# A change to a kernel

A Trainium2 kernel in raw Bass. Each change is traced through the code before it is run; then its result is given, and at the end why.

## The inputs

The reference program's inputs, by name, type and shape:

~~~text
x: float32 [1, 512, 512]
ctx_1024: float32 [1, 8192, 512]
itok_BxS_0_4095: int32 [1, 512]
itok_BxS2_1_4095: int32 [1, 8192]
L0_xattn_W_q: float32 [512, 512]
L0_xattn_b_q: float32 [512]
L0_xattn_W_kv: float32 [512, 1024]
L0_xattn_b_kv: float32 [1024]
L0_xattn_W_o: float32 [512, 512]
L0_xattn_b_o: float32 [512]
L0_attn_w_qkv: float32 [512, 1536]
L0_attn_w_o: float32 [512, 512]
L0_attn_log_scale: float32 [16]
L0_ffn_router_w: float32 [32, 512]
L0_ffn_router_bias: float32 [32]
L0_ffn_gate_w: float32 [32, 128, 512]
L0_ffn_up_w: float32 [32, 128, 512]
L0_ffn_down_w: float32 [32, 512, 128]
L0_ffn_sgate_w: float32 [512, 512]
L0_ffn_sup_w: float32 [512, 512]
L0_ffn_sdown_w: float32 [512, 512]
~~~

## The kernel

This version passes the check below. Parts that the changes do not touch are left out, as marked.

~~~python
import math
from contextlib import ExitStack
import concourse.bass as bass
from concourse import mybir
F32 = mybir.dt.float32
F32R = mybir.dt.float32r
I32 = mybir.dt.int32
ALU = mybir.AluOpType
ACT = mybir.ActivationFunctionType
AX = mybir.AxisListType.X
T = 512
D = 512
NKEY = 8192
NCH = 16
NE = 36
SCALE = 1.0 / math.sqrt(32.0)
EPS = 1e-5
MAGIC = 12582912.0
INV2PI = 0.15915494309189535
P2A = 6.28125
P2B = 0.0019350051879882812
P2C = 3.019915981956753e-07
HALF_PI = 1.5707963267948966
NEG = -1.0e30
class Engine:
    def __init__(self, e, sem):
        self.e, self.sem, self.n, self.seen = e, sem, 0, {}
    def wait(self, *marks):
        for m in marks:
            if m is None:
                continue
            if isinstance(m, list):
                self.wait(*m)
                continue
            sem, value = m
            if self.seen.get(id(sem), 0) < value:
                self.e.wait_ge(sem, value)
                self.seen[id(sem)] = value
    def sig(self, ins):
        self.n += 1
        ins.then_inc(self.sem, 1)
        return (self.sem, self.n)
    def last(self):
        return (self.sem, self.n) if self.n else None
class Lane:
    def __init__(self, sem):
        self.sem, self.n = sem, 0
    def dma(self, q, out, in_):
        out, in_ = (a.bitcast(F32) if a.dtype == F32R else a for a in (out, in_))
        q.e.dma_start(out, in_).then_inc(self.sem, 16)
        self.n += 16
        return (self.sem, self.n)
def build(nc, A, out):
    top = ExitStack()
    with top:
        def sem(name):
            return top.enter_context(nc.semaphore(name))
        PE = Engine(nc.tensor, sem("pe_done"))
        DV = Engine(nc.vector, sem("dve_done"))
        AC = Engine(nc.scalar, sem("act_done"))
        PL = Engine(nc.gpsimd, sem("pool_done"))
        SP = Engine(nc.sync, sem("sp_done"))
        lanes = []
        def lane(name):
            lanes.append(Lane(sem(name)))
            return lanes[-1]
        def stack():
            st = ExitStack()
            def sb(name, shape, dt=F32):
                return st.enter_context(nc.sbuf_tensor(name, shape, dt))
            return st, sb
        def barrier(but=()):
            marks = [x.last() for x in (PE, DV, AC, PL)] + [(l.sem, l.n) for l in lanes if l.n and l not in but]
            for x in (PE, DV, AC, PL, SP):
                x.wait(marks)
        def split(src, hi, lo, ready, free=None, lo_engine=None):
            AC.wait(ready, free)
            m = AC.sig(nc.scalar.copy(hi, src))
            x = lo_engine or DV
            x.wait(ready, free, m)
            return x.sig(x.e.tensor_tensor(lo, src, hi.bitcast(F32), ALU.subtract))
        def mm3(o, lh, ll, rh, rl, nk, first=True, last=True, between=None):
            for k in range(nk):
                nc.tensor.matmul(o, lh(k), rh(k), start=first and k == 0, stop=False)
                nc.tensor.matmul(o, lh(k), rl(k), start=False, stop=False)
                ins = nc.tensor.matmul(o, ll(k), rh(k), start=False, stop=last and k == nk - 1)
                if between and k < nk - 1:
                    between()
            return ins
        kscr = nc.dram_tensor("kscr", (4, NCH, 2, 128, 512), F32, kind="Internal").ap()
        vscr = nc.dram_tensor("vscr", (NCH, 128, 4, 512), F32, kind="Internal").ap()
        cscr = nc.dram_tensor("cscr", (8, 2, 2, 16, 2, 512), F32, kind="Internal").ap()
        qscr = nc.dram_tensor("qscr", (4, 128, 4, 512), F32, kind="Internal").ap()
        wscr = nc.dram_tensor("wscr", (NE, 512), F32, kind="Internal").ap()
        PS = top.enter_context(nc.psum_tensor("PS", [128, 8, 512], F32))
        base, sbp = stack()
        ident = sbp("ident", [128, 128])
        cst = sbp("cst", [128, 48])
        ones = sbp("ones", [128, 32])
        X = sbp("X", [128, 4, 512])
# ... lines 101 to 105 left out
        l_c = lane("l_const")
        l_a = lane("l_a")
        l_b = lane("l_b")
        l_w = lane("l_w")
        t_const = l_c.dma(SP, ident[:, :], A["c_ident"])
        t_const = l_c.dma(SP, cst[:, :], A["cst"])
        t_x = l_a.dma(SP, X[:, :, :], A["x"].rearrange("o (t p) d -> p (o t) d", p=128))
# ... lines 113 to 115 left out
        def layernorm_T(src, xn, hT, lT, ready, free=None):
            DV.wait(ready)
            for t in range(4):
                m = DV.sig(nc.vector.bn_stats(st6[:, t, :], src[:, t, :]))
            DV.wait(m)
            for t in range(4):
                m = DV.sig(nc.vector.bn_aggr(mv[:, t, :], st6[:, t, :]))
            AC.wait(m, t_eps)
            m = AC.sig(nc.scalar.activation(rstd[:, :], mv[:, :, 1], ACT.Sqrt, bias=epst[:, 0:1]))
            DV.wait(m)
            m = DV.sig(nc.vector.reciprocal(rstd[:, :], rstd[:, :]))
            DV.wait(m, free)
            norm = []
            for t in range(4):
                norm.append(DV.sig(nc.vector.tensor_scalar(xn[:, t, :], src[:, t, :], mv[:, t, 0:1], rstd[:, t:t + 1],
                                                           ALU.subtract, ALU.mult)))
            return transpose_split(lambda t, c: xn[:, t, c * 128:(c + 1) * 128], hT, lT, norm, free)
        def transpose_split(blk, hT, lT, ready, free=None):
            PE.wait(ready, t_const, free)
            tr = []
            for c in range(4):
                for t in range(4):
                    ins = nc.tensor.transpose(PS[:, c, t * 128:(t + 1) * 128], blk(t, c), ident[:, :])
                tr.append(PE.sig(ins))
            done = []
            for c in range(4):
                done.append(split(PS[:, c, :], hT[:, c, :], lT[:, c, :], tr[c], free))
            return done
        cross, sbc = stack()
        nm = sbc("nm", [128, 16, 4])
# ... lines 146 to 151 left out
        Qbd = sb1("Qbd", [128, 16, 512], F32R)
        def write_parts(q, ln, parts, first=0):
            for i, p_ in enumerate(parts):
                m_ = ln.dma(q, qscr[first + i], p_[:, :, :])
            return m_
        def stack_rows(q, ln, dst, which):
            for i, w_ in enumerate(which):
                m_ = ln.dma(q, dst[32 * i:32 * i + 32, :, :],
                            qscr[w_].rearrange("(p h) g n -> p (h g n)", h=4))
            return m_
# ... lines 162 to 169 left out
        red = sb0("red", [128, 1536])
# ... lines 171 to 201 left out
        t_q = layernorm_T(X, xn, xh, xl, t_x)
        DV.wait(tp, t_const)
        m = DV.sig(nc.vector.tensor_copy(ang[:, :], posi[:, :]))
        DV.wait(m)
# ... lines 206 to 219 left out
        ev = []
        for g in range(4):
# ... lines 222 to 227 left out
            ev.append(AC.sig(nc.scalar.activation(wq[:, g, :], PS[:, 4 + g, :], ACT.Identity, bias=cst[:, 8 + g:9 + g])))
        def swap(q, ln, dst, src):
            ln.dma(q, dst[0:64, :, :], src[64:128, :, :])
            return ln.dma(q, dst[64:128, :, :], src[0:64, :, :])
        SP.wait(ev, t_q)
        t_sw = swap(SP, l_b, xn, wq)
        cosq, sinq = cs3[:, 0, 1024:1536], cs3[:, 2, 1024:1536]
        DV.wait(ev, t_cs, t_sgn, t_sw)
        for g in range(4):
            a = DV.sig(nc.vector.tensor_tensor(wq[:, g, :], wq[:, g, :], cosq, ALU.mult))
# ... lines 238 to 242 left out
        for hd in range(4):
# ... lines 244 to 246 left out
        l_q = lane("l_q")
# ... lines 248 to 270 left out
        def load_y(c):
            if c < NCH:
                SP.wait(yhm.get(c - 1), ylm.get(c - 1))
                yin[c] = l_y.dma(SP, y[0][:, :, :], A["y"][c].rearrange("p (k n) -> p k n", k=4))
        def load_cs(c):
            if c < NCH:
                SP.wait(rope_done.get(c - 2))
                csm[c] = l_cs[c % 2].dma(SP, cs[c % 2][:, :, :],
                                         cscr[c // 2, c % 2].rearrange("s f t n -> (s f) (t n)")
                                         .rearrange("(p r) m -> p r m", r=1).to_broadcast([32, 4, 1024]))
        def split_y(c):
            if c >= NCH:
                return
            AC.wait(yin[c], k_use.get(c - 2))
            yhm[c] = AC.sig(nc.scalar.copy(yh[c % 2][:, :, :], y[0][:, :, :]))
            PL.wait(yin[c], k_use.get(c - 2), yhm[c])
            ylm[c] = PL.sig(nc.gpsimd.tensor_tensor(yl[c % 2][:, :, :], y[0][:, :, :], yh[c % 2][:, :, :].bitcast(F32),
                                                    ALU.subtract))
# ... lines 289 to 308 left out
        for c in range(NCH + 1):
            todo = [(c - 1, i) for i in range(32)] if c >= 1 else []
            kev, ropes = [], []
            if c < NCH:
# ... lines 313 to 315 left out
                for u in range(8):
# ... lines 317 to 319 left out
                    H, L = yh[c % 2], yl[c % 2]
                    def between():
                        if todo:
                            max_last[c - 1] = max_pair(*todo.pop(0))
# ... lines 324 to 335 left out
                    if u < 4:
                        AC.wait(rope_done.get(c - 1))
                        m = AC.sig(nc.scalar.activation(kr[:, u, :], PS[:, 6 + b, :], ACT.Identity,
                                                        bias=cst[:, 12 + u:13 + u]))
                        kev.append(m)
                    else:
                        AC.wait(v_out.get(c - 1))
                        m = AC.sig(nc.scalar.copy(vo[0][:, u - 4, :], PS[:, 6 + b, :]))
                        vlast = m
                    bank[1][b] = m
                    if u == 3:
                        SP.wait(kev)
                        t_sw = swap(SP, l_sw, ks, kr)
                        PL.wait(kev, csm[c])
                        cosb = cs[c % 2][:, 0, :]
                        sinb = cs[c % 2][:, 1, :]
                        PL.wait(t_sw)
                        for g in range(4):
                            a = PL.sig(nc.gpsimd.tensor_tensor(kr[:, g, :], kr[:, g, :], cosb, ALU.mult))
                            b_ = PL.sig(nc.gpsimd.tensor_tensor(ks[:, g, :], ks[:, g, :], sinb, ALU.mult))
                            PL.wait(a, b_)
                            ropes.append(PL.sig(nc.gpsimd.tensor_tensor(kr[:, g, :], kr[:, g, :], ks[:, g, :], ALU.add)))
                    between()
                SP.wait(vlast)
                v_out[c] = l_vo.dma(SP, vscr[c], vo[0][:, :, :])
                AC.wait(max_last.get(c - 2), kh_out.get(c - 2))
                for g in range(4):
                    AC.wait(ropes[g])
                    khm[c, g] = AC.sig(nc.scalar.copy(kh[c % 2][:, g, :], kr[:, g, :]))
                PL.wait(khm[c, 3], kl_out.get(c - 1))
                rope_done[c] = PL.sig(nc.gpsimd.tensor_tensor(kl[:, :, :], kr[:, :, :], kh[c % 2][:, :, :].bitcast(F32),
                                                              ALU.subtract))
# ... lines 368 to 380 left out
        R = [sbc(f"R{i}", [128, 4, 512], F32R) for i in range(4)]
        cs2 = sbc("cs2", [128, 2, 4, 512])
        s2, sb2 = stack()
        Qs = sb2("Qs", [128, 16, 512], F32R)
        nmT = sb2("nmT", [16, 512], F32R)
        kp = [sb2(f"kp{i}", [128, 4, 512], F32R) for i in range(3)]
        vt = [sb2(f"vt{i}", [128, 4, 128]) for i in range(3)]
        P = [sb2(f"P{i}", [128, 4, 512]) for i in range(4)]
        acc = [[sb2(f"acc{g}{i}", [128, 4, 512]) for i in range(2)] for g in range(2)]
        rec = sb2("rec", [128, 512])
        on = [sb2(f"on{i}", [128, 512]) for i in range(2)]
# ... lines 392 to 398 left out
        for qt in range(4):
# ... lines 400 to 405 left out
        NB = 4 * NCH
        kin, vin, qk_use, pv_use = {}, {}, {}, {}
        def load_k(n):
            if n >= NB:
                return
            g, c = n // NCH, n % NCH
            i = n % 3
            SP.wait(pv_use.get(n - 3), qk_use.get(n - 3))
            kin[n] = l_k[i].dma(SP, kp[i][0:64, :, :], kscr[g, c, 0].rearrange("(r p h) n -> r p (h n)", r=1, h=4)
                                .to_broadcast([2, 32, 2048]))
            kin[n] = l_k[i].dma(SP, kp[i][64:96, :, :], kscr[g, c, 1].rearrange("(p h) n -> p (h n)", h=4))
            vin[n] = l_v[i].dma(SP, vt[i][:, :, :], vscr[c][:, :, g * 128:(g + 1) * 128])
# ... lines 418 to 422 left out
        t_wo = l_w.dma(SP, acc[1][0][:, :, :], A["wo_x"].rearrange("(k p) n -> p k n", p=128))
        t_ex = AC.sig(nc.scalar.activation(ex[:, :], cst[:, 4:8], ACT.Exp))
        PL.wait(t_pos, t_ex, t_k1)
        def pool(ins):
            m_ = PL.sig(ins)
            PL.wait(m_)
            return m_
        pool(nc.gpsimd.tensor_scalar(pr2[:, :], n2[:, :], cst[:, 2:3], None, ALU.mult))
# ... lines 431 to 442 left out
        O, DEN = PS[:, 6, :], PS[:, 7, :]
        ofree = dfree = None
        LAG = 2
# ... lines 446 to 448 left out
        final = {}
        def on_pe(kt):
            return kt % 8 == 7
        def denominators(g):
            PE.wait(accm[64 * g + 62], accm[64 * g + 61])
            for i in range(2):
                for hd in range(4):
                    ins = nc.tensor.matmul(PS[32 * hd:32 * hd + 32, 7, :], ones[:, :], acc[g % 2][i][:, hd, :],
                                           start=False, stop=i == 1)
            accfree[g % 2] = final[g] = PE.sig(ins)
        def outputs(g):
            DV.wait(final[g])
            m_ = DV.sig(nc.vector.reciprocal(rec[:, :], DEN))
            DV.wait(m_, onm[g])
            free = m_
            o = on[g % 2]
            m_ = DV.sig(nc.vector.tensor_tensor(o[:, :], o[:, :], rec[:, :], ALU.mult))
            DV.wait(m_)
            m_ = DV.sig(nc.vector.tensor_scalar(o[:, :], o[:, :], cst[:, 16 + g:17 + g], None, ALU.add))
            DV.wait(m_)
            m_ = DV.sig(nc.vector.tensor_copy(R[0][:, g, :], o[:, :]))
            DV.wait(m_)
            return free, DV.sig(nc.vector.tensor_tensor(R[1][:, g, :], o[:, :], R[0][:, g, :].bitcast(F32), ALU.subtract))
        onm, out_done = {}, {}
        for s in range(total + LAG + 4):
            if s < total:
# ... lines 475 to 479 left out
                for pr in range(2):
# ... lines 481 to 488 left out
                    if j == 3:
                        qk_use[n] = m
                    AC.wait(m, Pfree.get(s - 4), accm.get(s - 4))
                    expm[s, pr] = spfree[b] = AC.sig(nc.scalar.activation(
                        P[s % 4][:, 2 * pr:2 * pr + 2, :], PS[:, 2 * b:2 * b + 2, :], ACT.Exp, scale=SCALE))
                if not on_pe(kt):
                    nth = kt - kt // 8
                    a = acc[g % 2][nth % 2]
                    before = [q for q in range(s - 1, s - 5, -1) if q >= 0 and not on_pe(q)][1] if nth >= 2 else None
                    DV.wait(expm[s, 0], expm[s, 1])
                    if nth < 2:
                        DV.wait(accfree[g % 2], t_wos if g == 1 else None)
                        accm[s] = DV.sig(nc.vector.tensor_copy(a[:, :, :], P[s % 4][:, :, :]))
                    else:
                        DV.wait(accm[before])
                        accm[s] = DV.sig(nc.vector.tensor_tensor(a[:, :, :], a[:, :, :], P[s % 4][:, :, :], ALU.add))
                if s == 8:
                    t_wos = split(acc[1][0][:, :, :], R[2][:, :, :], R[3][:, :, :], t_wo, None, PL)
            z = s - LAG
            if 0 <= z < total:
                n, j = z // 4, z % 4
                g, kt = z // 64, z % 64
                PE.wait(vin[n], expm[z, 0], expm[z, 1])
                if kt == 0:
                    PE.wait(ofree)
                for hd in range(4):
                    ins = nc.tensor.matmul(PS[32 * hd:32 * hd + 32, 6, :], vt[n % 3][:, j, 32 * hd:32 * hd + 32],
                                           P[z % 4][:, hd, :], start=kt == 0, stop=kt == 63)
                if kt == 63:
                    m = PE.sig(ins)
                    AC.wait(m)
                    onm[g] = ofree = AC.sig(nc.scalar.copy(on[g % 2][:, :], O))
                if on_pe(kt):
                    if kt == 7:
                        PE.wait(dfree)
                    for hd in range(4):
                        ins = nc.tensor.matmul(PS[32 * hd:32 * hd + 32, 7, :], ones[:, :], P[z % 4][:, hd, :],
                                               start=kt == 7, stop=False)
                Pfree[z] = pv_use[n] = PE.sig(ins) if kt != 63 or on_pe(63) else m
            if z >= 64 and z % 64 == 1:
                denominators(z // 64 - 1)
            if z >= 64 and z % 64 == 2:
                dfree, t_ot = outputs(z // 64 - 1)
        barrier()
        s2.close()
        me, sbe = stack()
        W = [sbe(f"We{i}", [128, 1536]) for i in range(3)]
        l_e = [lane(f"l_e{i}") for i in range(3)]
        sq, sbq = stack()
        V2 = sbq("V2", [128, 4, 512])
        QK = [sbq(f"QK{i}", [128, 16, 512], F32R) for i in range(2)]
        def project(extra):
            done = []
            for qt in range(4):
                PE_m = PE.sig(mm3(PS[:, qt, :], lambda k: R[0][:, k, qt * 128:(qt + 1) * 128],
                                  lambda k: R[1][:, k, qt * 128:(qt + 1) * 128],
                                  lambda k: R[2][:, k, :], lambda k: R[3][:, k, :], 4))
                DV.wait(PE_m)
                m_ = DV.sig(nc.vector.tensor_tensor(X[:, qt, :], X[:, qt, :], PS[:, qt, :], ALU.add))
                if extra is not None:
                    DV.wait(m_)
                    m_ = DV.sig(nc.vector.tensor_tensor(X[:, qt, :], X[:, qt, :], extra, ALU.add))
                done.append(m_)
            return done, PE_m
        sz, sbw = stack()
        bo = W[0][:, 0:512]
        xn2 = sbw("xn2", [128, 4, 512])
        qk = [sbw(f"qk{i}", [128, 4, 512]) for i in range(2)]
        w3 = [qk[0], qk[1], V2]
        w3h = [sbw(f"w3h{i}", [128, 4, 512], F32R) for i in range(2)] + [R[2]]
        w3l = [sbw(f"w3l{i}", [128, 4, 512], F32R) for i in range(2)] + [R[3]]
        qkh = sbw("qkh", [128, 4, 512], F32R)
        qkl = sbw("qkl", [128, 4, 512], F32R)
        t = l_c.dma(SP, bo, A["b_o"].to_broadcast([128, 512]))
        DV.wait(t)
        l_w3 = [lane(f"l_w3{i}") for i in range(3)]
        t_w3 = [l_w3[p_].dma(SP, w3[p_][:, :, :], A["w_qkv"].rearrange("(k p) n -> p k n", p=128)[:, :, p_ * 512:(p_ + 1) * 512])
                for p_ in range(3)]
        t_x, t_used = project(bo)
        SP.wait(t_x)
        AC.wait(t_ang2)
        m = AC.sig(nc.scalar.activation(cs2[:, 0, :, :], cs2[:, 1, :, :], ACT.Abs))
        AC.wait(m, t_eps)
        AC.sig(nc.scalar.activation(cs2[:, 1, :, :], cs2[:, 1, :, :], ACT.Sin))
        t_sin = AC.sig(nc.scalar.activation(cs2[:, 0, :, :], cs2[:, 0, :, :], ACT.Sin, scale=-1.0, bias=hpi[:, 0:1]))
        PL.wait(t_sin)
        t_cs2 = PL.sig(nc.gpsimd.tensor_scalar(cs2[:, 1, :, :], cs2[:, 1, :, :], cst[:, 1:2], None, ALU.mult))
        t_ws = [split(w3[p_][:, :, :], w3h[p_][:, :, :], w3l[p_][:, :, :], t_w3[p_], t_used if p_ == 2 else None, PL)
                for p_ in range(3)]
        t_xT = layernorm_T(X, xn2, R[0], R[1], t_x)
        qks = None
        rot = None
        stacked = []
        l_s = [lane(f"l_s{i}") for i in range(2)]
        for part in range(3):
            PE.wait(t_ws[part], t_xT)
            evs = []
            for u in range(4):
                o = PS[:, 4 + u, :]
                if part:
                    PE.wait(prev[u])
                if part < 2:
                    ins = mm3(o, lambda k: w3h[part][:, k, u * 128:(u + 1) * 128],
                              lambda k: w3l[part][:, k, u * 128:(u + 1) * 128],
                              lambda k: R[0][:, k, :], lambda k: R[1][:, k, :], 4)
                else:
                    ins = mm3(o, lambda k: R[0][:, k, u * 128:(u + 1) * 128], lambda k: R[1][:, k, u * 128:(u + 1) * 128],
                              lambda k: w3h[2][:, k, :], lambda k: w3l[2][:, k, :], 4)
                AC.wait(PE.sig(ins), t_ws[part])
                if part == 0:
                    ins = nc.scalar.mul(qk[0][:, u, :], o, SCALE)
                else:
                    ins = nc.scalar.copy((qk[1] if part == 1 else V2)[:, u, :], o)
                evs.append(AC.sig(ins))
            prev = evs
            if part < 2:
                SP.wait(evs, rot)
                x = qk[part]
                t = swap(SP, l_b, xn2, x)
                PL.wait(evs, t_cs2, t)
                a = PL.sig(nc.gpsimd.tensor_tensor(x[:, :, :], x[:, :, :], cs2[:, 0, :, :], ALU.mult))
                DV.wait(t, t_cs2)
                b = DV.sig(nc.vector.tensor_tensor(xn2[:, :, :], xn2[:, :, :], cs2[:, 1, :, :], ALU.mult))
                DV.wait(a, b)
                rot = DV.sig(nc.vector.tensor_tensor(x[:, :, :], x[:, :, :], xn2[:, :, :], ALU.add))
                m = split(x[:, :, :], qkh[:, :, :], qkl[:, :, :], rot, qks)
                SP.wait(m)
                qks = write_parts(SP, l_q, (qkh, qkl), 2 * part)
                SP.wait(qks)
                t_st = stack_rows(SP, l_s[part], QK[part], (0, 1, 0) if part == 0 else (2, 2, 3))
                stacked.append(t_st)
        for e in range(3):
            l_e[e].dma(SP, W[e][:, :], A["w_e"][e])
        barrier(l_e)
        sz.close()
        s4, sb4 = stack()
        idr = sb4("idr", [128, 128], F32R)
        mkr = sb4("mkr", [128, 128], F32R)
        mask = sb4("mask", [128, 128])
        Pm = [sb4(f"Pm{i}", [128, 2, 512]) for i in range(3)]
        PT = [sb4(f"PT{i}", [128, 4, 128]) for i in range(4)]
        mx = sb4("mx", [128, 64])
        sm = sb4("sm", [128, 4, 16])
        ri = sb4("ri", [128, 4, 16])
        at = sb4("at", [128, 4, 512])
        wo2 = sb4("wo2", [128, 4, 512])
        l_m = lane("l_m")
        t_mask = l_m.dma(SP, mask[:, :], A["c_mask"])
        t_wo = l_w.dma(SP, wo2[:, :, :], A["w_o"].rearrange("(k p) n -> p k n", p=128))
        AC.sig(nc.scalar.copy(idr[:, :], ident[:, :]))
        AC.wait(t_mask)
        t_mkr = AC.sig(nc.scalar.copy(mkr[:, :], mask[:, :]))
        t_wos = split(wo2[:, :, :], R[2][:, :, :], R[3][:, :, :], t_wo, None, PL)
        PE.wait(stacked, t_mkr)
        units = [(qt, hp) for qt in range(4) for hp in range(8)]
        mk = {}
        t_at = []
        nu = len(units)
        for s in range(nu + 3):
            if s < nu:
                qt, hp = units[s]
                w = 128 * (qt + 1)
                b = 2 * (s % 2)
                PE.wait(mk.get(("e", s - 2)))
                for i in range(2):
                    h = 2 * hp + i
                    hx = 4 * (h % 4) + h // 4
                    nc.tensor.matmul(PS[:, b + i, 0:w], QK[0][0:96, hx, qt * 128:(qt + 1) * 128], QK[1][0:96, hx, 0:w],
                                     start=True, stop=False)
                    ins = nc.tensor.matmul(PS[:, b + i, w - 128:w], idr[:, :], mkr[:, :], start=False, stop=True)
                DV.wait(PE.sig(ins))
                m = DV.sig(nc.vector.tensor_reduce(mx[:, 2 * s:2 * s + 2], PS[:, b:b + 2, 0:w], AX, ALU.max, negate=True))
                AC.wait(m, mk.get(("t", s - 3)))
                for i in range(2):
                    h = 2 * hp + i
                    mk["e", s] = AC.sig(nc.scalar.activation(Pm[s % 3][:, i, 0:w], PS[:, b + i, 0:w], ACT.Exp,
                                                             bias=mx[:, 2 * s + i:2 * s + i + 1],
                                                             accum_out=sm[:, qt, h:h + 1]))
            if 2 <= s < nu + 2:
                z = s - 2
                qt, hp = units[z]
                PE.wait(mk["e", z])
                for i in range(2):
                    PE.wait(mk.get(("c", z - 1, i)))
                    for j in range(qt + 1):
                        ins = nc.tensor.transpose(PS[:, 4 + i, j * 128:(j + 1) * 128],
                                                  Pm[z % 3][:, i, j * 128:(j + 1) * 128], ident[:, :])
                    mk["t", z] = PE.sig(ins)
                    x, cp = (AC, nc.scalar.copy) if i else (DV, nc.vector.tensor_copy)
                    x.wait(mk["t", z], mk.get(("v", z - 2)))
                    mk["c", z, i] = x.sig(cp(PT[2 * (z % 2) + i][:, 0:qt + 1, :],
                                             PS[:, 4 + i, 0:128 * (qt + 1)].rearrange("p (j n) -> p j n", n=128)))
            if s >= 3:
                z = s - 3
                qt, hp = units[z]
                for i in range(2):
                    h = 2 * hp + i
                    o = PS[:, 6 + qt % 2, h * 32:(h + 1) * 32]
                    PE.wait(mk["c", z, i])
                    if h == 0 and qt >= 2:
                        PE.wait(t_at[qt - 2])
                    for j in range(qt + 1):
                        ins = nc.tensor.matmul(o, PT[2 * (z % 2) + i][:, j, :], V2[:, j, h * 32:(h + 1) * 32],
                                               start=j == 0, stop=j == qt)
                mk["v", z] = m = PE.sig(ins)
                if hp == 7:
                    DV.wait(m, mk["e", z])
                    m = DV.sig(nc.vector.reciprocal(ri[:, qt, :], sm[:, qt, :]))
                    DV.wait(m)
                    t_at.append(DV.sig(nc.vector.tensor_tensor(
                        at[:, qt, :].rearrange("p (h d) -> p h d", d=32),
                        PS[:, 6 + qt % 2, :].rearrange("p (h d) -> p h d", d=32),
                        ri[:, qt, :].rearrange("p (h o) -> p h o", o=1).to_broadcast([128, 16, 32]), ALU.mult)))
        t = transpose_split(lambda t_, c: at[:, t_, c * 128:(c + 1) * 128], R[0], R[1], t_at, mk["e", nu - 1])
        PE.wait(t, t_wos)
        t_x, _ = project(None)
        barrier()
        s4.close()
        sq.close()
        mo, sbm = stack()
        xh3, xl3 = R[0], R[1]
        xn3 = sbm("xn3", [128, 4, 512])
        rw = sbm("rw", [128, 4, 32])
        rwh = sbm("rwh", [128, 4, 32], F32R)
        rwl = sbm("rwl", [128, 4, 32], F32R)
        rb = sbm("rb", [128, 32])
        lg = sbm("lg", [128, 4, 32])
        sc = sbm("sc", [128, 4, 32])
        m8 = sbm("m8", [128, 4, 8])
        col = sbm("col", [128, 4, 4])
        rp = sbm("rp", [128, 4, 32])
        wT = sbm("wT", [NE, 512])
        Eh = [sbm(f"Eh{i}", [128, 1536], F32R) for i in range(3)]
        El = [sbm(f"El{i}", [128, 1536], F32R) for i in range(3)]
        wb = [sbm(f"wb{i}", [128, 512]) for i in range(3)]
        sg = [sbm(f"sg{i}", [128, 512]) for i in range(2)]
        hf_ = [sbm(f"hf{i}", [128, 512]) for i in range(2)]
        hh = [sbm(f"hh{i}", [128, 512], F32R) for i in range(2)]
        hl_ = [sbm(f"hl{i}", [128, 512], F32R) for i in range(2)]
        l_wb = [lane(f"l_wb{i}") for i in range(3)]
        win, wbin, es, dn, hm, sgm, um = {}, {}, {}, {}, {}, {}, {}
        def load_e(e):
            if e >= NE:
                return
            SP.wait(es.get(e - 3))
            win[e] = l_e[e % 3].dma(SP, W[e % 3][:, :], A["w_e"][e])
        def load_wb(e):
            if e >= NE:
                return
            SP.wait(hm.get(e - 3))
            wbin[e] = l_wb[e % 3].dma(SP, wb[e % 3][:, :], wscr[e:e + 1, :].to_broadcast([128, 512]))
        def split_e(e):
            if e < NE:
                es[e] = split(W[e % 3][:, :], Eh[e % 3][:, :], El[e % 3][:, :], win[e], dn.get(e - 3), PL)
        t_rw = l_w.dma(SP, rw[:, :, :], A["router_w"].rearrange("(k p) n -> p k n", p=128))
        t_rw = l_w.dma(SP, rb[:, :], A["router_b"].to_broadcast([128, 32]))
        for e in range(3):
            win[e] = (l_e[e].sem, l_e[e].n)
        split_e(0)
        split_e(1)
        t_xT = layernorm_T(X, xn3, xh3, xl3, t_x)
        t_wT0 = PL.sig(nc.gpsimd.memset(wT[:, :], 1.0))
        PE.wait(split(rw[:, :, :], rwh[:, :, :], rwl[:, :, :], t_rw), t_xT)
        for t in range(4):
            ins = mm3(PS[:, 0, t * 32:(t + 1) * 32], lambda k: xh3[:, k, t * 128:(t + 1) * 128],
                      lambda k: xl3[:, k, t * 128:(t + 1) * 128], lambda k: rwh[:, k, :], lambda k: rwl[:, k, :], 4)
        m = PE.sig(ins)
        DV.wait(m)
# ... lines 757 to 790 left out
        def weights_out():
            PE.wait(t_rp)
            for t in range(4):
                ins = nc.tensor.transpose(PS[0:32, 1, t * 128:(t + 1) * 128], rp[:, t, :], ident[:, :])
            m = PE.sig(ins)
            AC.wait(m, t_wT0)
            m = AC.sig(nc.scalar.copy(wT[0:32, :], PS[0:32, 1, :]))
            SP.wait(m)
            t_ws = l_c.dma(SP, wscr, wT[:, :])
            return t_ws
        PE.wait(t_xT)
        def weigh(e):
            x = hf_[e % 2][:, :]
            DV.wait(um[e], wbin[e])
            m_ = DV.sig(nc.vector.tensor_tensor(x, x, wb[e % 3][:, :], ALU.mult))
            hm[e] = split(x, hh[e % 2][:, :], hl_[e % 2][:, :], m_, dn.get(e - 2))
        for e in range(NE + 1):
            if e < NE:
                if e >= 1:
                    split_e(e + 1)
                H, L = Eh[e % 3], El[e % 3]
                PE.wait(es[e])
                marks = []
                for i in range(2):
                    PE.wait(um.get(e - 2))
                    ins = mm3(PS[:, 4 + 2 * (e % 2) + i, :],
                              lambda k: H[:, i * 512 + k * 128:i * 512 + (k + 1) * 128],
# ... lines 818 to 824 left out
                G, U = PS[:, 4 + 2 * (e % 2), :], PS[:, 5 + 2 * (e % 2), :]
                AC.wait(marks[0], hm.get(e - 2))
                sgm[e] = AC.sig(nc.scalar.activation(sg[e % 2][:, :], G, ACT.Silu))
                DV.wait(sgm[e], marks[1], hm.get(e - 2))
                um[e] = DV.sig(nc.vector.tensor_tensor(hf_[e % 2][:, :], sg[e % 2][:, :], U, ALU.mult))
                weigh(e)
# ... lines 831 to 833 left out
            if e >= 1:
                z = e - 1
                PE.wait(hm[z])
                H, L = Eh[z % 3][:, 1024:1536], El[z % 3][:, 1024:1536]
# ... lines 838 to 845 left out
        SP.wait(m)
        l_out = lane("l_out")
        t_out = l_out.dma(SP, out.rearrange("o (t p) d -> p (o t) d", p=128), X[:, :, :])
        SP.wait([(l.sem, l.n) for l in lanes if l.n])
        mo.close()
        me.close()
        cross.close()
        base.close()
INV_FREQ = None
def kernel(**inputs):
    import numpy as np
    import concourse.bacc as _bacc
    from concourse import mybir as _mybir
    from concourse.bass_utils import run_bass_kernel_spmd as _run
    I = {k: np.asarray(v) for k, v in inputs.items()}
    f = np.float32
    ar = {}
    ar["x"] = I["x"]
    ar["y"] = np.ascontiguousarray(I["ctx_1024"][0].reshape(NCH, 512, 4, 128).transpose(0, 3, 2, 1)).reshape(NCH, 128, 2048)
    ar["pos_q"] = I["itok_BxS_0_4095"]
    ar["pos_k"] = I["itok_BxS2_1_4095"]
    ar["wo_x"] = I["L0_xattn_W_o"]
    ar["b_o"] = I["L0_xattn_b_o"].reshape(1, 512)
    half, pair, head = np.meshgrid(np.arange(2), np.arange(16), np.arange(4), indexing="ij")
    perm_x = np.concatenate([((4 * g + head) * 32 + 16 * half + pair).ravel() for g in range(4)])
    perm = np.concatenate([((4 * g + head) * 32 + 2 * pair + half).ravel() for g in range(4)])
    ar["wq"] = np.ascontiguousarray(I["L0_xattn_W_q"][:, perm_x])
    ar["wkv"] = np.ascontiguousarray(I["L0_xattn_W_kv"][:, np.concatenate([perm_x, 512 + np.arange(512)])])
    cols = np.concatenate([perm, 512 + perm, 1024 + np.arange(512)])
    ar["w_qkv"] = np.ascontiguousarray(I["L0_attn_w_qkv"][:, cols])
    ar["w_o"] = I["L0_attn_w_o"]
    invf = (f(1.0) / np.power(f(10000.0), np.arange(0, 32, 2, dtype=f) / f(32))).astype(f)
    gam = np.array((14.134725142, 21.022039639, 25.01085758, 30.424876126, 32.935061588, 37.586178159, 40.918719012,
                    43.327073281, 48.005150881, 49.773832478, 52.970321478, 56.446247697, 59.347044003, 60.831778525,
                    65.112544048, 67.079810529), dtype=f)
    inv2 = (f(1.0) / (gam / gam[0])).astype(f)
    p = np.arange(128)
    cst = np.zeros((128, 48), f)
    cst[:, 0] = invf[p % 16]
    cst[:, 1] = np.where(p < 64, -1.0, 1.0)
    cst[:, 2] = inv2[(p // 4) % 16]
    cst[:, 3] = invf[(p // 4) % 16]
    for g in range(4):
        cst[:, 4 + g] = I["L0_attn_log_scale"][4 * g + p % 4]
        cst[:, 8 + g] = I["L0_xattn_b_q"][perm_x[128 * g + p]]
        cst[:, 12 + g] = I["L0_xattn_b_kv"][perm_x[128 * g + p]]
        cst[:, 16 + g] = I["L0_xattn_b_kv"][512 + 128 * g + p]
        cst[:, 20 + g] = p % 4 == g
    ar["cst"] = cst
    ar["c_ident"] = np.eye(128, dtype=f)
    ar["c_pos"] = np.arange(512, dtype=f).reshape(1, 512)
    ar["c_mask"] = np.where(p[None, :] <= p[:, None], 0.0, NEG).astype(f)
    ar["router_w"] = np.ascontiguousarray(I["L0_ffn_router_w"].T)
    ar["router_b"] = I["L0_ffn_router_bias"].reshape(1, 32)
    gate = np.concatenate([I["L0_ffn_gate_w"], I["L0_ffn_sgate_w"].reshape(4, 128, 512)])
    up = np.concatenate([I["L0_ffn_up_w"], I["L0_ffn_sup_w"].reshape(4, 128, 512)])
    down = np.concatenate([I["L0_ffn_down_w"].transpose(0, 2, 1),
                           I["L0_ffn_sdown_w"].reshape(512, 4, 128).transpose(1, 2, 0)])
    w_e = np.empty((NE, 128, 1536), f)
    w_e[:, :, 0:512] = gate.reshape(NE, 128, 4, 128).transpose(0, 3, 2, 1).reshape(NE, 128, 512)
    w_e[:, :, 512:1024] = up.reshape(NE, 128, 4, 128).transpose(0, 3, 2, 1).reshape(NE, 128, 512)
    w_e[:, :, 1024:1536] = down
    ar["w_e"] = w_e
    nc = _bacc.Bacc("TRN2", target_bir_lowering=False, num_devices=1, dynamic_dma_scratch_size=1024)
    feed, A = {}, {}
    for name, a in ar.items():
        a = np.ascontiguousarray(a)
        feed["in_" + name] = a
        A[name] = nc.dram_tensor("in_" + name, a.shape, _mybir.dt.from_np(a.dtype), kind="ExternalInput").ap()
    out = nc.dram_tensor("out_0", (1, 512, 512), _mybir.dt.float32, kind="ExternalOutput").ap()
# ... lines 916 to 919 left out
~~~

## The check

Each version is built for the chip and then run in the instruction-level simulator with its race detector on. The run must end, and the outputs must be finite and agree with the reference within bounds. A version can fail by a data race, a semaphore race, a deadlock, NaN or inf, wrong values, a read of memory that it has not written, or a refusal by the build. The simulator fills memory that was never written with NaN and refuses most reads of bytes that still belong to an earlier tile.

## Change 1, to the kernel above

~~~diff
--- before.py
+++ after.py
@@ -536,7 +536,7 @@
         l_e = [lane(f"l_e{i}") for i in range(3)]
         sq, sbq = stack()
         V2 = sbq("V2", [128, 4, 512])
-        QK = [sbq(f"QK{i}", [128, 16, 512], F32R) for i in range(2)]
+        Qm = [sbq(f"Qm{i}", [128, 16, 512], F32R) for i in range(2)]
         def project(extra):
             done = []
             for qt in range(4):
@@ -555,12 +555,20 @@
         xn2 = sbw("xn2", [128, 4, 512])
         qk = [sbw(f"qk{i}", [128, 4, 512]) for i in range(2)]
         w3 = [qk[0], qk[1], V2]
-        w3h = [sbw(f"w3h{i}", [128, 4, 512], F32R) for i in range(2)] + [R[2]]
-        w3l = [sbw(f"w3l{i}", [128, 4, 512], F32R) for i in range(2)] + [R[3]]
         qkh = sbw("qkh", [128, 4, 512], F32R)
         qkl = sbw("qkl", [128, 4, 512], F32R)
+        idr = sbw("idr", [128, 128], F32R)
+        mask = W[1][:, 0:256].rearrange("p (t n) -> p t n", t=2)
+        mkr = sbw("mkr", [128, 2, 128], F32R)
+        l_m = lane("l_m")
+        sel = sbw("sel", [4, 4, 128], F32R)
+        mx = nm[:, :, :].rearrange("p (g t) h -> p g t h", g=4)
+        sw, sbv = stack()
+        w3h = [sbv(f"w3h{i}", [128, 4, 512], F32R) for i in range(2)] + [R[2]]
+        w3l = [sbv(f"w3l{i}", [128, 4, 512], F32R) for i in range(2)] + [R[3]]
         t = l_c.dma(SP, bo, A["b_o"].to_broadcast([128, 512]))
         DV.wait(t)
+        t_mask = l_m.dma(SP, mask, A["c_mask"])
         l_w3 = [lane(f"l_w3{i}") for i in range(3)]
         t_w3 = [l_w3[p_].dma(SP, w3[p_][:, :, :], A["w_qkv"].rearrange("(k p) n -> p k n", p=128)[:, :, p_ * 512:(p_ + 1) * 512])
                 for p_ in range(3)]
@@ -576,17 +584,20 @@
         t_ws = [split(w3[p_][:, :, :], w3h[p_][:, :, :], w3l[p_][:, :, :], t_w3[p_], t_used if p_ == 2 else None, PL)
                 for p_ in range(3)]
         t_xT = layernorm_T(X, xn2, R[0], R[1], t_x)
-        qks = None
-        rot = None
-        stacked = []
-        l_s = [lane(f"l_s{i}") for i in range(2)]
+        AC.wait(t_const)
+        AC.sig(nc.scalar.copy(idr[:, :], ident[:, :]))
+        AC.wait(t_mask)
+        t_mkr = AC.sig(nc.scalar.copy(mkr[:, :, :], mask))
+        l_u = [lane(f"l_u{i}") for i in range(4)]
+        kh2, kl2 = qkh, qkl
+        prev = [None] * 4
+        qm, km, rotq = [], [], []
         for part in range(3):
             PE.wait(t_ws[part], t_xT)
             evs = []
             for u in range(4):
                 o = PS[:, 4 + u, :]
-                if part:
-                    PE.wait(prev[u])
+                PE.wait(prev[u])
                 if part < 2:
                     ins = mm3(o, lambda k: w3h[part][:, k, u * 128:(u + 1) * 128],
                               lambda k: w3l[part][:, k, u * 128:(u + 1) * 128],
@@ -599,111 +610,125 @@
                     ins = nc.scalar.mul(qk[0][:, u, :], o, SCALE)
                 else:
                     ins = nc.scalar.copy((qk[1] if part == 1 else V2)[:, u, :], o)
-                evs.append(AC.sig(ins))
+                ev = AC.sig(ins)
+                evs.append(ev)
+                if part == 2:
+                    continue
+                x, y_ = qk[part][:, u, :], xn2[:, u, :]
+                SP.wait(ev, rotq[u] if part else None)
+                l_u[u].dma(SP, xn2[0:64, u, :], qk[part][64:128, u, :])
+                t = l_u[u].dma(SP, xn2[64:128, u, :], qk[part][0:64, u, :])
+                PL.wait(ev, t_cs2, t)
+                a = PL.sig(nc.gpsimd.tensor_tensor(x, x, cs2[:, 0, u, :], ALU.mult))
+                DV.wait(t, t_cs2)
+                b = DV.sig(nc.vector.tensor_tensor(y_, y_, cs2[:, 1, u, :], ALU.mult))
+                DV.wait(a, b)
+                rot = DV.sig(nc.vector.tensor_tensor(x, x, y_, ALU.add))
+                m = split(x, qkh[:, u, :], qkl[:, u, :], rot, qm[u] if part else None)
+                if part == 0:
+                    rotq.append(m)
+                    DV.wait(m)
+                    PL.wait(m)
+                    for hd in range(4):
+                        h_ = DV.sig(nc.vector.tensor_scalar(Qm[0][:, 4 * u + hd, :], qkh[:, u, :].bitcast(F32),
+                                                            cst[:, 20 + hd:21 + hd], None, ALU.mult))
+                        l_ = PL.sig(nc.gpsimd.tensor_scalar(Qm[1][:, 4 * u + hd, :], qkl[:, u, :].bitcast(F32),
+                                                            cst[:, 20 + hd:21 + hd], None, ALU.mult))
+                    qm.append([h_, l_])
+                else:
+                    km.append(m)
             prev = evs
-            if part < 2:
-                SP.wait(evs, rot)
-                x = qk[part]
-                t = swap(SP, l_b, xn2, x)
-                PL.wait(evs, t_cs2, t)
-                a = PL.sig(nc.gpsimd.tensor_tensor(x[:, :, :], x[:, :, :], cs2[:, 0, :, :], ALU.mult))
-                DV.wait(t, t_cs2)
-                b = DV.sig(nc.vector.tensor_tensor(xn2[:, :, :], xn2[:, :, :], cs2[:, 1, :, :], ALU.mult))
-                DV.wait(a, b)
-                rot = DV.sig(nc.vector.tensor_tensor(x[:, :, :], x[:, :, :], xn2[:, :, :], ALU.add))
-                m = split(x[:, :, :], qkh[:, :, :], qkl[:, :, :], rot, qks)
-                SP.wait(m)
-                qks = write_parts(SP, l_q, (qkh, qkl), 2 * part)
-                SP.wait(qks)
-                t_st = stack_rows(SP, l_s[part], QK[part], (0, 1, 0) if part == 0 else (2, 2, 3))
-                stacked.append(t_st)
+        t_v = evs
+        AC.wait(km)
+        AC.sig(nc.scalar.copy(sel[:, :, :], ident[0:4, 0:4].rearrange("p (h o) -> p h o", o=1).to_broadcast([4, 4, 128])))
+        SP.wait(rotq, km, t_mkr)
+        t_wo = l_w.dma(SP, qk[0][:, :, :], A["w_o"].rearrange("(k p) n -> p k n", p=128))
         for e in range(3):
             l_e[e].dma(SP, W[e][:, :], A["w_e"][e])
+        t_wos = split(qk[0][:, :, :], R[2][:, :, :], R[3][:, :, :], t_wo, t_v, PL)
+        sw.close()
+        s4, sb4 = stack()
+        P4 = [sb4(f"P4{i}", [128, 4, 512]) for i in range(3)]
+        nmT = sb4("nmT2", [4, 4, 512], F32R)
+        red, nmt, sfree, pvu, odn = {}, {}, {}, {}, {}
+        redn = [None]
+        def maxima(g, i):
+            qt, pr = i // 2, i % 2
+            w = 128 * (qt + 1)
+            PE.wait(qm[g], km[g], t_mkr, redn[0], t_v)
+            for j in range(2):
+                hd = 2 * pr + j
+                nc.tensor.matmul(PS[:, 4 + j, 0:w], Qm[0][:, 4 * g + hd, qt * 128:(qt + 1) * 128], kh2[:, g, 0:w],
+                                 start=True, stop=False)
+                ins = nc.tensor.matmul(PS[:, 4 + j, w - 128:w], idr[:, :], mkr[:, 0, :], start=False, stop=True)
+            DV.wait(PE.sig(ins))
+            redn[0] = red[g] = DV.sig(nc.vector.tensor_reduce(mx[:, g, qt, 2 * pr:2 * pr + 2], PS[:, 4:6, 0:w], AX, ALU.max,
+                                                              negate=True))
+        def max_rows(g):
+            PE.wait(red[g])
+            for qt in range(4):
+                ins = nc.tensor.transpose(PS[0:4, 4, qt * 128:(qt + 1) * 128], mx[:, g, qt, :], ident[:, :])
+            AC.wait(PE.sig(ins), t_v)
+            redn[0] = nmt[g] = AC.sig(nc.scalar.copy(nmT[0:4, g, :], PS[0:4, 4, :]))
+        def values(z):
+            g, kt = z // 4, z % 4
+            w0 = 128 * kt
+            PE.wait(ex4[z])
+            if kt == 0 and g:
+                PE.wait(odn[g - 1])
+            for lhs, bk in ((None, 6), (ones, 7)):
+                for hd in range(4):
+                    l_ = V2[:, kt, 128 * g + 32 * hd:128 * g + 32 * hd + 32] if lhs is None else lhs[:, :]
+                    ins = nc.tensor.matmul(PS[32 * hd:32 * hd + 32, bk, w0:512], l_, P4[z % 3][:, hd, 0:512 - w0],
+                                           start=kt == 0, stop=kt == 3)
+            pvu[z] = PE.sig(ins)
+            if kt == 3:
+                o_, d_ = xn2[:, 2 * (g % 2), :], xn2[:, 2 * (g % 2) + 1, :]
+                AC.wait(pvu[z], res.get(g - 2), km)
+                AC.sig(nc.scalar.copy(o_, PS[:, 6, :]))
+                odn[g] = AC.sig(nc.scalar.copy(d_, PS[:, 7, :]))
+                DV.wait(odn[g])
+                m_ = DV.sig(nc.vector.reciprocal(d_, d_))
+                DV.wait(m_)
+                m_ = DV.sig(nc.vector.tensor_tensor(o_, o_, d_, ALU.mult))
+                res[g] = split(o_, R[0][:, g, :], R[1][:, g, :], m_)
+        ex4, res = {}, {}
+        for i in range(8):
+            maxima(0, i)
+        max_rows(0)
+        np_ = 0
+        for s in range(16 + 2):
+            if s < 16:
+                g, kt = s // 4, s % 4
+                w = 512 - 128 * kt
+                PE.wait(nmt[g])
+                for pr in range(2):
+                    b = 2 * (np_ % 2)
+                    PE.wait(sfree.get(np_ - 2))
+                    for j in range(2):
+                        hd = 2 * pr + j
+                        q_ = slice(128 * kt, 512)
+                        o = PS[:, b + j, 0:w]
+                        nc.tensor.matmul(o, kh2[:, g, kt * 128:(kt + 1) * 128], Qm[0][:, 4 * g + hd, q_], start=True, stop=False)
+                        nc.tensor.matmul(o, kh2[:, g, kt * 128:(kt + 1) * 128], Qm[1][:, 4 * g + hd, q_], start=False, stop=False)
+                        nc.tensor.matmul(o, kl2[:, g, kt * 128:(kt + 1) * 128], Qm[0][:, 4 * g + hd, q_], start=False, stop=False)
+                        nc.tensor.matmul(o, sel[0:4, hd, :], nmT[0:4, g, q_], start=False, stop=False)
+                        ins = nc.tensor.matmul(PS[:, b + j, 0:128], idr[:, :], mkr[:, 1, :], start=False, stop=True)
+                    AC.wait(PE.sig(ins), pvu.get(s - 3))
+                    sfree[np_] = ex4[s] = AC.sig(nc.scalar.activation(P4[s % 3][:, 2 * pr:2 * pr + 2, 0:w],
+                                                                      PS[:, b:b + 2, 0:w], ACT.Exp))
+                    np_ += 1
+                    if g < 3:
+                        maxima(g + 1, 2 * kt + pr)
+                if kt == 3 and g < 3:
+                    max_rows(g + 1)
+            if s >= 2:
+                values(s - 2)
+        PE.wait(list(res.values()), t_wos)
+        t_x, _ = project(None)
         barrier(l_e)
+        s4.close()
         sz.close()
-        s4, sb4 = stack()
-        idr = sb4("idr", [128, 128], F32R)
-        mkr = sb4("mkr", [128, 128], F32R)
-        mask = sb4("mask", [128, 128])
-        Pm = [sb4(f"Pm{i}", [128, 2, 512]) for i in range(3)]
-        PT = [sb4(f"PT{i}", [128, 4, 128]) for i in range(4)]
-        mx = sb4("mx", [128, 64])
-        sm = sb4("sm", [128, 4, 16])
-        ri = sb4("ri", [128, 4, 16])
-        at = sb4("at", [128, 4, 512])
-        wo2 = sb4("wo2", [128, 4, 512])
-        l_m = lane("l_m")
-        t_mask = l_m.dma(SP, mask[:, :], A["c_mask"])
-        t_wo = l_w.dma(SP, wo2[:, :, :], A["w_o"].rearrange("(k p) n -> p k n", p=128))
-        AC.sig(nc.scalar.copy(idr[:, :], ident[:, :]))
-        AC.wait(t_mask)
-        t_mkr = AC.sig(nc.scalar.copy(mkr[:, :], mask[:, :]))
-        t_wos = split(wo2[:, :, :], R[2][:, :, :], R[3][:, :, :], t_wo, None, PL)
-        PE.wait(stacked, t_mkr)
-        units = [(qt, hp) for qt in range(4) for hp in range(8)]
-        mk = {}
-        t_at = []
-        nu = len(units)
-        for s in range(nu + 3):
-            if s < nu:
-                qt, hp = units[s]
-                w = 128 * (qt + 1)
-                b = 2 * (s % 2)
-                PE.wait(mk.get(("e", s - 2)))
-                for i in range(2):
-                    h = 2 * hp + i
-                    hx = 4 * (h % 4) + h // 4
-                    nc.tensor.matmul(PS[:, b + i, 0:w], QK[0][0:96, hx, qt * 128:(qt + 1) * 128], QK[1][0:96, hx, 0:w],
-                                     start=True, stop=False)
-                    ins = nc.tensor.matmul(PS[:, b + i, w - 128:w], idr[:, :], mkr[:, :], start=False, stop=True)
-                DV.wait(PE.sig(ins))
-                m = DV.sig(nc.vector.tensor_reduce(mx[:, 2 * s:2 * s + 2], PS[:, b:b + 2, 0:w], AX, ALU.max, negate=True))
-                AC.wait(m, mk.get(("t", s - 3)))
-                for i in range(2):
-                    h = 2 * hp + i
-                    mk["e", s] = AC.sig(nc.scalar.activation(Pm[s % 3][:, i, 0:w], PS[:, b + i, 0:w], ACT.Exp,
-                                                             bias=mx[:, 2 * s + i:2 * s + i + 1],
-                                                             accum_out=sm[:, qt, h:h + 1]))
-            if 2 <= s < nu + 2:
-                z = s - 2
-                qt, hp = units[z]
-                PE.wait(mk["e", z])
-                for i in range(2):
-                    PE.wait(mk.get(("c", z - 1, i)))
-                    for j in range(qt + 1):
-                        ins = nc.tensor.transpose(PS[:, 4 + i, j * 128:(j + 1) * 128],
-                                                  Pm[z % 3][:, i, j * 128:(j + 1) * 128], ident[:, :])
-                    mk["t", z] = PE.sig(ins)
-                    x, cp = (AC, nc.scalar.copy) if i else (DV, nc.vector.tensor_copy)
-                    x.wait(mk["t", z], mk.get(("v", z - 2)))
-                    mk["c", z, i] = x.sig(cp(PT[2 * (z % 2) + i][:, 0:qt + 1, :],
-                                             PS[:, 4 + i, 0:128 * (qt + 1)].rearrange("p (j n) -> p j n", n=128)))
-            if s >= 3:
-                z = s - 3
-                qt, hp = units[z]
-                for i in range(2):
-                    h = 2 * hp + i
-                    o = PS[:, 6 + qt % 2, h * 32:(h + 1) * 32]
-                    PE.wait(mk["c", z, i])
-                    if h == 0 and qt >= 2:
-                        PE.wait(t_at[qt - 2])
-                    for j in range(qt + 1):
-                        ins = nc.tensor.matmul(o, PT[2 * (z % 2) + i][:, j, :], V2[:, j, h * 32:(h + 1) * 32],
-                                               start=j == 0, stop=j == qt)
-                mk["v", z] = m = PE.sig(ins)
-                if hp == 7:
-                    DV.wait(m, mk["e", z])
-                    m = DV.sig(nc.vector.reciprocal(ri[:, qt, :], sm[:, qt, :]))
-                    DV.wait(m)
-                    t_at.append(DV.sig(nc.vector.tensor_tensor(
-                        at[:, qt, :].rearrange("p (h d) -> p h d", d=32),
-                        PS[:, 6 + qt % 2, :].rearrange("p (h d) -> p h d", d=32),
-                        ri[:, qt, :].rearrange("p (h o) -> p h o", o=1).to_broadcast([128, 16, 32]), ALU.mult)))
-        t = transpose_split(lambda t_, c: at[:, t_, c * 128:(c + 1) * 128], R[0], R[1], t_at, mk["e", nu - 1])
-        PE.wait(t, t_wos)
-        t_x, _ = project(None)
-        barrier()
-        s4.close()
         sq.close()
         mo, sbm = stack()
         xh3, xl3 = R[0], R[1]
@@ -894,7 +919,8 @@
     ar["cst"] = cst
     ar["c_ident"] = np.eye(128, dtype=f)
     ar["c_pos"] = np.arange(512, dtype=f).reshape(1, 512)
-    ar["c_mask"] = np.where(p[None, :] <= p[:, None], 0.0, NEG).astype(f)
+    mk = np.where(p[None, :] <= p[:, None], 0.0, NEG).astype(f)
+    ar["c_mask"] = np.ascontiguousarray(np.stack([mk, mk.T], axis=1))
     ar["router_w"] = np.ascontiguousarray(I["L0_ffn_router_w"].T)
     ar["router_b"] = I["L0_ffn_router_bias"].reshape(1, 32)
     gate = np.concatenate([I["L0_ffn_gate_w"], I["L0_ffn_sgate_w"].reshape(4, 128, 512)])
~~~

### Trace

1. Hunks in order.
 - `QK` becomes `Qm`, same two [128,16,512] F32R tiles.
 - The `sz` stack gains `idr`, `mkr` [128,2,128] and `sel` [4,4,128]. `mask` becomes a view of `W[1]`, `mx` a view of `nm`. `w3h`/`w3l` move to an inner stack `sw`. Lane `l_m` and the mask DMA move up.
 - Before the part loop: copies to `idr` and `mkr`, four lanes `l_u`, `prev=[None]*4`.
 - Part loop: swap, rotation and split run per `u`. `Qm[0]`/`Qm[1]` are filled on VectorE and GpSimd. The `qscr` round trip goes.
 - `w_o` lands in `qk[0]` and is split to R[2], R[3]. `sw` closes, and `s4` opens with `P4` and `nmT2`.
 - Attention is rewritten: transposed scores in banks 0-3, maxima in 4-5, values in 6, denominators in 7. The middle barrier goes; `barrier(l_e)` now follows `project`.
 - Host: `c_mask` becomes (128,2,128).

2. Space. Per partition, bytes.
 - Base: ident 512 + cst 192 + ones 128 + X 8192 = 9024.
 - Cross: nm 256 + R 32768 + cs2 16384 = 49408.
 - W is 18432. V2 and Qm are 73728.
 - `sz`: xn2, qk, qkh, qkl 40960 + idr 512 + mkr 1024 + sel 2048 = 44544. `sw` is 32768.
 - Total 227904. The Trainium skill gives 224 KiB active = 229376, less DMA scratch; the code asks for `dynamic_dma_scratch_size=1024`, leaving 228352 if that is bytes.
 - That leaves 448 for the unprinted small tiles (`st6`, `mv`, `rstd`, `epst`, `hpi`, roughly 150-250 if shaped as used). Lines 101-105 and 146-151 are left out, so the margin is thin but not shown to be exceeded.
 - `P4` (24576) plus `nmT2` (8192) equals 32768, exactly what `sw` releases.

3. Does reusing the `sw` bytes without a barrier race? `P4` and `nmT` are written only by ScalarE.
 - The first `nmT` write waits `AC.wait(PE.sig(ins), t_v)` and `P4` writes wait the score matmul's mark. Both come after all projection matmuls on TensorE, whose matmuls complete in order.
 - TensorE had also waited `t_ws[part]`, the GpSimd writes of `w3l`. Readers and writers are thus ordered before reuse.
 - Closing order is sw, s4, sz, sq: last in, first out.

4. The mask in `W[1]`. The write follows the barrier before `s2.close()`. The reader is `t_mkr = AC.sig(nc.scalar.copy(mkr..., mask))`. The overwriting `l_e` DMAs come after `SP.wait(rotq, km, t_mkr)`. `W[0]` (bo) is read by VectorE in `project(bo)`, closed by `SP.wait(t_x)`. Shapes agree: stack axis 1 gives [128,2,128].

5. Rotation, part 0, u=0.
 - The DMA into `xn2[0:64,0,:]` overwrites layernorm data. Were its readers done? `SP.wait(ev)` is a ScalarE mark after a matmul that TensorE issued after the transposes reading xn2.
 - Both DMAs raise `l_u[0]` to 32, and only 32 is waited on, the full sum. GpSimd rewrites x after `t`; VectorE multiplies y_ after `t`; the add waits `a, b`.
 - Part 1, u=0: SP waits `rotq[0]`, behind the last read of y_, and behind GpSimd's own wait on 32. The count rises to 64 with no ambiguity.
 - Part 1, u=3 is the same with `l_u[3]`. `split(..., qm[u])` waits both `h_` and `l_` before `qkh`/`qkl` turn from q to k.

6. Are `Qm` entries right and complete? At u=3, hd=3 index 15 is written, so 0..15 are filled. The factor is `cst[:,20+hd]` = (p%4==hd), and `perm` puts head fastest, so p%4 is the head. `qm` keeps the last mark of each in-order engine. GpSimd reads and writes the same partitions of SBUF only, which is legal.

7. `qk[0]` reuse for `w_o`. Readers in part 0 are the swap DMA, GpSimd, VectorE and the split; `rotq` follows all of them. R[2]/R[3] were read by part 2 on TensorE; `t_v` is the evacuation behind it. The old `V2` contents are read by the GpSimd split; `AC.wait(PE.sig(ins), t_ws[part])` precedes the V2 rewrite.

8. Maxima, g=0, i=0: qt=0, pr=0, w=128. Banks 4 and 5 were last read by part 2's evacuation; `PE.wait(..., t_v)` covers them. The reduce writes `mx[:,0,0,0:2]`, two columns from [128,2,128].
 - i=1 waits `redn[0]`. i=7: qt=3, w=512, heads 2-3.
 - `max_rows` waits `red[g]`, then writes `PS[0:4,4,...]`; ScalarE copies to `nmT[0:4,g,:]`, and `redn[0]` becomes that mark, so the next maxima waits.
 - `nm` lives in `cross`, and its old readers are behind the barrier. All 16 words of each g are written before the transposes.

9. Scores, s=0: w=512, np_=0, banks 0-1. Earlier readers of those banks are layernorm's splits, covered by `PE.wait(t_ws[part], t_xT)`. np_=1 uses banks 2-3; np_=2 waits `sfree[0]`.
 - Each head: `start=True` on its own bank, then lo terms, `sel` with `nmT`, and the mask on 0:128. `sel[0:4,hd,:]` is row hd of the identity, giving minus the max per query on every key row. It precedes `nmt[0]` on ScalarE, so `PE.wait(nmt[g])` covers it.
 - `mkr[:,1,:]` is mk.T: key k, query q zero where k<=q. The first 128 columns are queries 128kt.., the diagonal block.
 - s=15: w=128; the mask covers all columns. -1e30 stays finite, and exp gives 0.
 - The max uses only hi parts; the same shift enters numerator and denominator, so it cancels.

10. Values. At s=2, z=0, `ex4[0]` is the second exp. `start=kt==0` writes all 512 columns in four different quadrants of banks 6 and 7, and the Trainium skill makes the zero region bank by quadrant, so the heads do not clear each other. z=3 has w0=384 and reads `P4[0][:,hd,0:128]`, the width written at s=3.
 - Slot reuse: s=3 waits `pvu[0]`, set at s=2. s=15 waits `pvu[12]`.
 - z=4 waits `odn[0]`. z=15 runs at s=17.
 - Output columns: V2 head 4g+hd, partition 32hd+d, giving feature 128g+32hd+d, as `project` needs.

11. Evacuation. g=0 writes xn2 rows 0,1 after `km`, behind part 1's last read of xn2. g=2 waits `res[0]`, VectorE's lo mark, which follows ScalarE's hi read. R[0]/R[1] were read by parts 0-2 on TensorE, before `pvu`. Each VectorE read after write carries a wait. Row 0 always keeps its diagonal key, so no reciprocal of zero arises.

12. Can waits form a cycle? Every mark waited on was issued earlier in the program text, including `odn[g-1]`, `nmt[g]` and `res.get(g-2)`. No cycle can form from these.

13. End. `PE.wait(list(res.values()), t_wos)` covers R[0..3]. Banks 0-3 were released by `ex4[15]`, awaited at values(15). `barrier(l_e)` then drains the rest before `s4`, `sz`, `sq` close; `W` stays in `me`, and `win` still carries the l_e counts.

14. Weighing. No race, wrong operand or unwritten read emerged. The riskiest new access is the ScalarE write of `P4`/`nmT2` onto former `w3h`/`w3l` bytes, closed by `AC.wait(PE.sig(ins), ...)`. The remaining doubt is the space margin in step 2, resting on unprinted small tiles. The forecast is a pass.

Verdict before the run: it passes the check (chance of passing: 80 in 100).

### Result

The version passed the check.

## Why change 1 passed

A near version failed with a semaphore race:

~~~text
SemaphoreRace: DVE (I-11311) waits for semaphore $105 l_const >= 176, which can be met by SP (I-11293) (incremented it to 176) and also by SP (I-11295) (incremented it to 192): on hardware the wait may pass after either.
~~~

From that version to this one:

~~~diff
--- before.py
+++ after.py
@@ -561,4 +561,5 @@
         mask = W[1][:, 0:256].rearrange("p (t n) -> p t n", t=2)
         mkr = sbw("mkr", [128, 2, 128], F32R)
+        l_m = lane("l_m")
         sel = sbw("sel", [4, 4, 128], F32R)
         mx = nm[:, :, :].rearrange("p (g t) h -> p g t h", g=4)
@@ -568,5 +569,5 @@
         t = l_c.dma(SP, bo, A["b_o"].to_broadcast([128, 512]))
         DV.wait(t)
-        t_mask = l_c.dma(SP, mask, A["c_mask"])
+        t_mask = l_m.dma(SP, mask, A["c_mask"])
         l_w3 = [lane(f"l_w3{i}") for i in range(3)]
         t_w3 = [l_w3[p_].dma(SP, w3[p_][:, :, :], A["w_qkv"].rearrange("(k p) n -> p k n", p=128)[:, :, p_ * 512:(p_ + 1) * 512])
~~~

The easiest place to break is the early mask load. The change issues it on SP straight after the load of `bo`. `DV.wait(t)` stops VectorE only, so SP does not wait and both DMAs are in flight together.

The near version put both on `l_c`. The message says the DVE wait for `l_const >= 176` can be met by SP (I-11293), which brings it to 176, and by SP (I-11295), which brings it to 192. These are likely the `bo` and mask DMAs: the message gives ids, not lines.

The deciding rule is in the Trainium skill's DMA page: engines finish independently, each adding one, so two DMAs in flight on one semaphore let the second fill the first's count. The message agrees. On a chip, `project(bo)` could then add bytes of `bo` that had not landed (not run).

Here `l_m = lane("l_m")` and `t_mask = l_m.dma(SP, mask, A["c_mask"])` leave only the `bo` DMA able to meet that wait. The starting kernel also had its own `l_m`, and loaded the mask after `barrier(l_e)`, which covers every lane in use except the `l_e` lanes. The simulator pass settles nothing about a chip.

The trace in hindsight. The forecast was right. The deciding risk was missed: step 1 notes that lane `l_m` and the mask DMA move up, but step 4 tests only the bytes in `W[1]` and `W[0]` and the mask's shape, and never asks whether the DMA shares a semaphore with that of `bo`. Step 5 applies the right rule, but only to `l_u`, where 32 and then 64 are each the full sum.

Step 2's sum recounts to 227904, with 448 left under its reading of the scratch size. Its "roughly 150-250" for the unprinted tiles was a guess; the build's acceptance settles that the space fits. The pass agrees with steps 3 and 5 on the reused bytes as the simulator checks them.

To carry over. When a change moves a DMA next to another whose wait sits on a different engine, check that the two do not share a completion semaphore, unless the wait counts both or the increment it does not count is ordered after the wait or after the increments it counts. That wait by itself does not hold the issuing queue back.
